# A change to a kernel

A Trainium2 kernel in Tile. Each change is traced through the code before it is run; then its result is given, and at the end why.

## The inputs

The reference program's inputs, by name, type and shape:

~~~text
L0_attn_x: float32 [16, 512, 128]
L0_attn_qkv_w: float32 [384, 128]
L0_attn_qkv_b: float32 [384]
L0_attn_proj_w: float32 [128, 128]
L0_attn_proj_b: float32 [128]
L0_ffn_router_w: float32 [160, 128]
L0_ffn_expert_bias: float32 [160]
L0_ffn_w_gate: float32 [160, 64, 128]
L0_ffn_w_down: float32 [160, 128, 64]
L0_ffn_w_gate_shared: float32 [64, 128]
L0_ffn_w_down_shared: float32 [128, 64]
L0_c: float32 [16, 128]
L0_wmod: float32 [128, 768]
~~~

## The kernel

This version passes the check below. Parts that the changes do not touch are left out, as marked.

~~~python
from contextlib import ExitStack
from itertools import chain
from types import SimpleNamespace
import concourse.bass as bass
import concourse.tile as tile
from concourse import mybir
# ... lines 7 to 12 stand in the diff
PSUM = bass.MemoryType.PSUM
SA, CA, GA, SB, CB, GB = range(6)
NB = 16
S = 512
D = 128
P = 128
NBLK = S // P
H = 16
HD = 8
HP = 32
NG = H * HP // P
# ... lines 24 to 32 stand in the diff
SCALE = HD ** -0.5
OFF = [sum(S - P * a for a in range(i)) for i in range(NBLK + 1)]
@with_exitstack
# ... lines 36 to 43 stand in the diff
    def load_x(eng, b):
        eng.dma_start(
            out=x[:, b * NBLK : (b + 1) * NBLK, :],
            in_=t["x"][b].rearrange("(n p) d -> p n d", p=P),
# ... lines 48 to 77 stand in the diff
    with tc.tile_pool(name="pmod", bufs=1, space=PSUM) as pp, tc.tile_pool(
        name="smod", bufs=1
    ) as sp:
        sc = sp.tile([D, NB], FP)
        nc.scalar.activation(sc, cT, AF.Silu)
        pm = pp.tile([D, 6, NB], FP)
        for k in range(6):
            nc.tensor.matmul(
                pm[:, k, :], lhsT=wmod[:, k * D : (k + 1) * D], rhs=sc, start=True, stop=True
            )
        nc.vector.tensor_copy(mod, pm)
        for k in (CA, CB):
            nc.vector.tensor_scalar(mod[:, k, :], mod[:, k, :], 1.0, None, ALU.add)
        for k in (GA, GB):
            g = mod[:, k, :]
            sign = sp.tile([D, NB], FP)
            nc.vector.tensor_scalar(sign, g, 0.0, 2.0, ALU.is_ge, ALU.mult)
            nc.vector.tensor_scalar(sign, sign, 1.0, None, ALU.subtract)
            mag = sp.tile([D, NB], FP)
            nc.vector.tensor_scalar(mag, g, -1.0, None, ALU.mult)
            nc.vector.tensor_tensor(mag, mag, g, ALU.max)
            nc.vector.tensor_scalar(mag, mag, 0.25, None, ALU.max)
# ... lines 100 to 106 stand in the diff
        nc.vector.bn_aggr(stat[:, n, :], six)
    def invert(stat, sl):
        nc.scalar.activation(stat[:, sl, 1], stat[:, sl, 1], AF.Sqrt, bias=eps)
        nc.vector.reciprocal(stat[:, sl, 1], stat[:, sl, 1])
    def normalized(pool, stat, n):
        xn = pool.tile([P, D], FP, tag="xn", name="xn", bufs=4)
        nc.vector.tensor_scalar(
            xn, x[:, n, :], stat[:, n, 0:1], stat[:, n, 1:2], ALU.subtract, ALU.mult
        )
        return xn
    def first_statistics(blocks):
        for n in range(blocks.start, blocks.stop):
            moments(stat1, n)
# ... lines 120 to 127 stand in the diff
def attention(tc, c, x, mod, statistics, normalization):
    nc = tc.nc
    stat1, stat2 = statistics
    first_statistics, moments, normalized = normalization
    with ExitStack() as ctx:
        sb = ctx.enter_context(tc.tile_pool(name="attn", bufs=2))
        pads = ctx.enter_context(tc.tile_pool(name="pads", bufs=1))
        ps = ctx.enter_context(tc.tile_pool(name="attn_ps", bufs=1, space=PSUM))
        def bank2():
            return ps.tile([P, 2, S], FP, tag="s", name="s", bufs=3)
        kpad = pads.tile([P, NBLK, H, HP], FP, tag="kpad", name="kpad")
        qpads = [
            pads.tile([P, NBLK, H, HP], FP, tag=f"qpad{i}", name=f"qpad{i}") for i in range(2)
        ]
        vpads = [
            pads.tile([P, NBLK, H, HP], FP, tag=f"vpad{i}", name=f"vpad{i}") for i in range(2)
        ]
        for n, pad in enumerate((kpad, qpads[0], vpads[0], qpads[1], vpads[1])):
            (nc.gpsimd if n % 2 else nc.vector).memset(pad, 0.0)
        for pad in (kpad, *vpads):
            nc.gpsimd.memset(pad[:, :, :, HD : HD + 1], 1.0)
        def masked(sc, mask):
            nc.vector.tensor_tensor(sc, sc, mask.unsqueeze(1).broadcast_to([P, 2, P]), ALU.add)
        kTs, qTs = {}, {}
        def prepare(b):
            n0 = b * NBLK
            xns = [normalized(sb, stat1, n0 + j) for j in range(NBLK)]
            yield
            pt = bank2()
            for j in range(NBLK):
                nc.tensor.transpose(pt[:, 0, j * P : (j + 1) * P], xns[j], c.ident)
            hT = sb.tile([D, S], FP, tag="hT", name="hT")
            nc.vector.tensor_scalar(
                hT, pt[:, 0, :], mod[:, CA, b : b + 1], mod[:, SA, b : b + 1], ALU.mult, ALU.add
            )
            yield
            qpad, v = qpads[b % 2], vpads[b % 2]
            for half in range(2):
                js = slice(2 * half, 2 * half + 2)
                pq = bank2()
                for jj in range(2):
                    j = 2 * half + jj
                    nc.tensor.matmul(
                        pq[:, jj, 0 : 3 * D],
                        lhsT=hT[:, j * P : (j + 1) * P],
                        rhs=c.wqkv,
                        start=True,
                        stop=True,
                    )
                qk = sb.tile([P, 2, 2 * H, HD], FP, tag="qk", name="qk")
                nc.vector.tensor_tensor(
                    qk.rearrange("p j h d -> p j (h d)"),
                    pq[:, :, 0 : 2 * D],
                    c.bqkv[:, 0 : 2 * D].unsqueeze(1).broadcast_to([P, 2, 2 * D]),
                    ALU.add,
                )
                nc.vector.tensor_tensor(
                    v[:, js, :, 0:HD],
                    pq[:, :, 2 * D : 3 * D].rearrange("p j (h d) -> p j h d", d=HD),
                    c.bqkv[:, 2 * D : 3 * D]
                    .rearrange("p (h d) -> p h d", d=HD)
                    .unsqueeze(1)
                    .broadcast_to([P, 2, H, HD]),
                    ALU.add,
                )
                yield
                ra = sb.tile([P, 2, 2 * H, HD], FP, tag="ra", name="ra", bufs=1)
                rb = sb.tile([P, 2, 2 * H, HD], FP, tag="rb", name="rb", bufs=1)
                nc.gpsimd.tensor_tensor(
                    ra, qk, c.cos[:, js, :].unsqueeze(2).broadcast_to([P, 2, 2 * H, HD]), ALU.mult
                )
                lo, hi = slice(0, HD // 2), slice(HD // 2, HD)
                for to, of in ((lo, hi), (hi, lo)):
                    nc.vector.tensor_tensor(
                        rb[:, :, :, to],
                        qk[:, :, :, of],
                        c.sin[:, js, to].unsqueeze(2).broadcast_to([P, 2, 2 * H, HD // 2]),
                        ALU.mult,
                    )
                nc.vector.tensor_tensor(
                    qpad[:, js, :, 0:HD], ra[:, :, 0:H, :], rb[:, :, 0:H, :], ALU.add
                )
                nc.gpsimd.tensor_tensor(
                    kpad[:, js, :, 0:HD], ra[:, :, H:, :], rb[:, :, H:, :], ALU.add
                )
                yield
            for g in range(NG):
                kT = kTs[b, g] = sb.tile([P, S], FP, tag="kT", name="kT", bufs=6)
                qT = qTs[b, g] = sb.tile([P, S], FP, tag="qT", name="qT", bufs=5)
                pt = bank2()
                for side, pad in ((0, kpad), (1, qpad)):
                    for j in range(NBLK):
                        nc.tensor.transpose(
                            pt[:, side, j * P : (j + 1) * P],
                            pad[:, j, 4 * g : 4 * g + 4, :].rearrange("p h d -> p (h d)"),
                            c.ident,
                        )
                nc.scalar.copy(kT, pt[:, 0, :])
                nc.vector.tensor_copy(qT, pt[:, 1, :])
                yield
        def maxima(b, g):
            kT, qT, qpad = kTs[b, g], qTs[b, g], qpads[b % 2]
            for j in range(NBLK):
                n = P * (j + 1)
                for pr in range(2):
                    sc = bank2()
                    for a in range(2):
                        r = HP * (2 * pr + a)
                        nc.tensor.matmul(
                            sc[:, a, 0:n],
                            lhsT=qT[r : r + HD, j * P : (j + 1) * P],
                            rhs=kT[r : r + HD, 0:n],
# ... lines 240 to 242 left out
                    masked(sc[:, :, n - P : n], c.mask_q)
                    h = 4 * g + 2 * pr
                    nc.vector.tensor_reduce(
                        qpad[:, j, h : h + 2, HD], sc[:, :, 0:n], AX.X, ALU.max, negate=True
                    )
        def shifted(b, g):
            pt = bank2()
            for j in range(NBLK):
                nc.tensor.transpose(
                    pt[:, 0, j * P : (j + 1) * P],
                    qpads[b % 2][:, j, 4 * g : 4 * g + 4, :].rearrange("p h d -> p (h d)"),
                    c.ident,
                )
            qm = sb.tile([P, S], FP, tag="qm", name="qm")
            nc.scalar.copy(qm, pt[:, 0, :])
            return qm
        def exponentials(b, g, pr, qm):
            kT = kTs[b, g]
            pT = sb.tile([P, 2, OFF[NBLK]], FP, tag="pT", name="pT")
            for i in range(NBLK):
                n = S - P * i
                sc = bank2()
                for a in range(2):
                    r = HP * (2 * pr + a)
                    nc.tensor.matmul(
                        sc[:, a, 0:n],
                        lhsT=kT[r : r + HD + 1, i * P : (i + 1) * P],
                        rhs=qm[r : r + HD + 1, i * P : S],
# ... lines 271 to 273 left out
                masked(sc[:, :, 0:P], c.mask_k)
                nc.scalar.activation(
                    pT[:, :, OFF[i] : OFF[i] + n], sc[:, :, 0:n], AF.Exp, scale=SCALE
                )
            return pT
        def weighted(b, g, pr, pT, av):
            v = vpads[b % 2]
            for i in range(NBLK):
                for a in range(2):
                    r = 2 * pr + a
                    nc.tensor.matmul(
                        av[HP * r : HP * (r + 1), i * P : S],
                        lhsT=v[:, i, 4 * g + r, :],
                        rhs=pT[:, a, OFF[i] : OFF[i + 1]],
                        start=(i == 0),
                        stop=(i == NBLK - 1),
                    )
        def collect(g, av, att):
            avs = sb.tile([P, S], FP, tag="avs", name="avs")
            nc.scalar.copy(avs, av)
            yield
            pt = bank2()
            for j in range(NBLK):
                nc.tensor.transpose(
                    pt[:, 0, j * P : (j + 1) * P], avs[:, j * P : (j + 1) * P], c.ident
                )
            wide = pt[:, 0, :].rearrange("p (j h d) -> p j h d", j=NBLK, d=HP)
            rs = sb.tile([P, NBLK, P // HP], FP, tag="rs", name="rs")
            nc.vector.reciprocal(rs, wide[:, :, :, HD])
            n = HD * P // HP
            nc.vector.tensor_tensor(
                att[:, :, g * n : (g + 1) * n].rearrange("p j (h d) -> p j h d", d=HD),
                wide[:, :, :, 0:HD],
                rs.unsqueeze(3).broadcast_to([P, NBLK, P // HP, HD]),
                ALU.mult,
            )
            yield
        def project(b, att):
            n0 = b * NBLK
            pt = bank2()
            for j in range(NBLK):
                nc.tensor.transpose(pt[:, 0, j * P : (j + 1) * P], att[:, j, :], c.ident)
            aT = sb.tile([D, S], FP, tag="aT", name="aT")
            nc.scalar.copy(aT, pt[:, 0, :])
            yield
            py = bank2()
            nc.tensor.matmul(py[:, 0, :], lhsT=c.wproj, rhs=aT, start=True, stop=True)
            yT = sb.tile([D, S], FP, tag="yT", name="yT")
            nc.vector.tensor_scalar(
                yT, py[:, 0, :], c.bproj, mod[:, GA, b : b + 1], ALU.add, ALU.mult
            )
            yield
            pt = bank2()
            for j in range(NBLK):
                nc.tensor.transpose(
                    pt[:, 0, j * P : (j + 1) * P], yT[:, j * P : (j + 1) * P], c.ident
                )
            xb = x[:, n0 : n0 + NBLK, :]
            nc.vector.tensor_tensor(
                xb, xb, pt[:, 0, :].rearrange("p (j d) -> p j d", d=D), ALU.add
            )
            for j in range(NBLK):
                moments(stat2, n0 + j)
            yield
        drain(prepare(0))
        first_statistics(slice(NBLK, NB * NBLK))
        ending = iter(())
        for b in range(NB):
            coming = prepare(b + 1) if b + 1 < NB else iter(())
            att = sb.tile([P, NBLK, D], FP, tag="att", name="att")
            maxima(b, 0)
            for g in range(NG):
                qm = shifted(b, g)
                if g + 1 < NG:
                    maxima(b, g + 1)
                next(ending, None)
                av = ps.tile([P, S], FP, tag="av", name="av", bufs=2)
                last = None
                for pr in range(2):
                    pT = exponentials(b, g, pr, qm)
                    if last is not None:
                        weighted(b, g, *last, av)
                    last = (pr, pT)
                    next(ending, None)
                    next(coming, None)
                weighted(b, g, *last, av)
                next(coming, None)
                ended = collect(g, av, att)
                next(ended)
                ending = chain(ending, ended)
# ... lines 364 to 397 stand in the diff
                        pl[:, jj, :],
                        lhsT=hT[:, j * P : (j + 1) * P],
                        rhs=c.wrout,
                        start=True,
                        stop=True,
                    )
                nc.vector.tensor_tensor(
                    prob[:, 2 * half : 2 * half + 2, :],
                    pl,
# ... lines 407 to 515 stand in the diff
    import numpy as np
    bf = ml_dtypes.bfloat16
    half = HD // 2
    freqs = np.float32(1.0) / np.float32(10000.0) ** (
        np.arange(half, dtype=np.float32) / np.float32(half)
    )
    angles = np.arange(S, dtype=np.float32)[:, None] * freqs[None, :].astype(np.float32)
    cos, sin = np.cos(angles), np.sin(angles)
    by_block = lambda a: np.ascontiguousarray(
# ... lines 525 to 542 stand in the diff
    import concourse.bacc as bacc
    from concourse.bass_utils import run_bass_kernel_spmd
    a = {k.removeprefix("L0_"): np.asarray(v) for k, v in inputs.items()}
    arrays = {
        "x": a["attn_x"],
        "cT": a["c"].T,
        "wmod": a["wmod"],
        "wqkvT": a["attn_qkv_w"].T,
        "bqkv": a["attn_qkv_b"],
        "wprojT": a["attn_proj_w"].T,
        "bproj": a["attn_proj_b"].reshape(D, 1),
        "wroutT": a["ffn_router_w"].T,
# ... lines 555 to 561 stand in the diff
    nc = bacc.Bacc("TRN2", target_bir_lowering=False, num_devices=1)
    given, aps = {}, {}
    for name, v in arrays.items():
        v = np.ascontiguousarray(v)
        given[f"in_{name}"] = v
        aps[name] = nc.dram_tensor(
            f"in_{name}", v.shape, mybir.dt.from_np(v.dtype), kind="ExternalInput"
        ).ap()
    out = nc.dram_tensor("out", _OUT, FP, kind="ExternalOutput").ap()
    with tile.TileContext(nc) as tc:
        block_kernel(tc, aps, out)
    r = run_bass_kernel_spmd(nc, [given], core_ids=[0])
    return r.results[0]["out"]
~~~

## The check

Each version is built for the chip and then run in the instruction-level simulator with its race detector on. The run must end, and the outputs must be finite and agree with the reference within bounds. A version can fail by a data race, a semaphore race, a deadlock, NaN or inf, wrong values, a read of memory that it has not written, or a refusal by the build. The simulator fills memory that was never written with NaN and refuses most reads of bytes that still belong to an earlier tile. Tile gives a tile its slot at its first write; tiles of one tag take their slots in the order in which the code first writes them, while other ready work may be reordered; a deadlock over slots is found when the kernel is built.

## Change 1, to the kernel above

~~~diff
--- before.py
+++ after.py
@@ -7,6 +7,7 @@
 from concourse._compat import with_exitstack
 FP = mybir.dt.float32
 BF = mybir.dt.bfloat16
+I32 = mybir.dt.int32
 AF = mybir.ActivationFunctionType
 ALU = mybir.AluOpType
 AX = mybir.AxisListType
@@ -24,9 +25,13 @@
 E = 160
 I = 64
 NC = E * I // P
-NT = 4
-ET = E // NT
-CT = ET // 2
+NGR = 4
+GB_ = NB // NGR
+TB = GB_ * NBLK
+TOPK = 8
+NK = TOPK * TB + NC - 1
+FAR = 1e30
+TINY = 1e-30
 EPS = 1e-5
 TOPK_EPS = 1e-9
 ROUTED = 2.5
@@ -36,8 +41,11 @@
 def block_kernel(ctx: ExitStack, tc: tile.TileContext, t: dict, out: bass.AP):
     nc = tc.nc
     const = ctx.enter_context(tc.tile_pool(name="const", bufs=1))
-    def load(name, shape, dt=FP, rows=False):
-        dst = const.tile(shape, dt, tag=name, name=name)
+    stats = ctx.enter_context(tc.tile_pool(name="stats", bufs=4))
+    early = ExitStack()
+    early_pool = early.enter_context(tc.tile_pool(name="early", bufs=1))
+    def load(name, shape, dt=FP, rows=False, pool=const):
+        dst = pool.tile(shape, dt, tag=name, name=name)
         nc.sync.dma_start(out=dst, in_=t[name].partition_broadcast(P) if rows else t[name])
         return dst
     x = const.tile([P, NB * NBLK, D], FP, tag="x", name="x")
@@ -48,30 +56,44 @@
         )
     load_x(nc.gpsimd, 0)
     cT = load("cT", [D, NB])
-    wmod = load("wmod", [D, 6 * D])
+    wmod = load("wmod", [D, 6 * D], pool=early_pool)
     c = SimpleNamespace(
         ident=load("ident", [P, P]),
-        wqkv=load("wqkvT", [D, 3 * D]),
-        bqkv=load("bqkv", [P, 3 * D], rows=True),
-        cos=load("cos", [P, NBLK, HD]),
-        sin=load("sin", [P, NBLK, HD]),
-        mask_q=load("mask_q", [P, P]),
-        mask_k=load("mask_k", [P, P]),
+        wqkv=load("wqkvT", [D, 3 * D], pool=early_pool),
+        bqkv=load("bqkv", [P, 3 * D], rows=True, pool=early_pool),
+        cos=load("cos", [P, NBLK, HD], pool=early_pool),
+        sin=load("sin", [P, NBLK, HD], pool=early_pool),
+        mask_q=load("mask_q", [P, P], pool=early_pool),
+        mask_k=load("mask_k", [P, P], pool=early_pool),
     )
     for b in range(1, NB):
         load_x(nc.sync if b % 2 else nc.gpsimd, b)
-    c.wproj = load("wprojT", [D, D])
+    c.wproj = load("wprojT", [D, D], pool=early_pool)
     c.bproj = load("bproj", [D, 1])
-    c.identb = load("identb", [P, P], BF)
     c.wrout = load("wroutT", [D, E])
     c.bias_e = load("bias_e", [P, E], rows=True)
     c.wgs = load("wgsT", [D, I])
     c.wds = load("wdsT", [I, D])
-    c.sel = load("sel", [3 * ET, CT, P], BF)
-    c.wg = const.tile([D, NC, P], FP, tag="wg", name="wg")
+    c.bias_p = load("bias_p", [NC, 2])
+    c.onesb = load("onesb", [P, P], BF)
+    c.ones = load("ones", [P, 1])
+    c.earlier = load("earlier", [P, P], BF)
+    c.pairs = load("pairs", [NC, 2, NC])
+    c.spread = load("spread", [NC, 2, E])
+    c.blocks = load("blocks", [P, NK])
+    c.slots = load("slots", [P, NK])
+    c.wg = const.tile([D, NC, P + 2], FP, tag="wg", name="wg")
     for k in range(8):
         sl = slice(k * NC // 8, (k + 1) * NC // 8)
         nc.gpsimd.dma_start(out=c.wg[:, sl, :], in_=t["wgT"][:, sl, :])
+    xg = [tc.dram_tile([NK * P, D], FP, name=f"xg{i}") for i in range(2)]
+    yg = [tc.dram_tile([NK * P, D], FP, name=f"yg{i}") for i in range(2)]
+    zeros = early_pool.tile([P, 1, D], FP, tag="zeros", name="zeros")
+    nc.gpsimd.memset(zeros, 0.0)
+    for rows in xg:
+        view = rows.rearrange("(p n) d -> p n d", p=P)
+        for k in range(0, NK, 23):
+            nc.sync.dma_start(out=view[:, k : k + 23, :], in_=zeros.broadcast_to([P, 23, D]))
     eps = const.tile([P, 1], FP, tag="eps", name="eps")
     nc.vector.memset(eps, EPS)
     mod = const.tile([D, 6, NB], FP, tag="mod", name="mod")
@@ -100,7 +122,6 @@
             nc.vector.tensor_tensor(g, sign, mag, ALU.mult)
     stat1 = const.tile([P, NB * NBLK, 2], FP, tag="stat1", name="stat1")
     stat2 = const.tile([P, NB * NBLK, 2], FP, tag="stat2", name="stat2")
-    stats = ctx.enter_context(tc.tile_pool(name="stats", bufs=4))
     def moments(stat, n):
         six = stats.tile([P, 6], FP, tag="six", name="six")
         nc.vector.bn_stats(six, x[:, n, :])
@@ -120,8 +141,9 @@
         invert(stat1, blocks)
     first_statistics(slice(0, NBLK))
     attention(tc, c, x, mod, (stat1, stat2), (first_statistics, moments, normalized))
+    early.close()
     invert(stat2, slice(0, NB * NBLK))
-    experts(tc, c, t["wdT"], x, mod, stat2, normalized, out)
+    experts(tc, c, t, x, mod, stat2, (xg, yg), out)
 def drain(steps):
     for _ in steps:
         pass
@@ -364,34 +386,67 @@
             drain(coming)
             ending = chain(ending, project(b, att))
         drain(ending)
-def experts(tc, c, wdT, x, mod, stat2, normalized, out):
+def experts(tc, c, t, x, mod, stat2, slots, out):
     nc = tc.nc
-    LAG = 2
     with ExitStack() as ctx:
-        wp = ctx.enter_context(tc.tile_pool(name="wd", bufs=1))
+        wp = ctx.enter_context(tc.tile_pool(name="moew", bufs=1))
+        gp = ctx.enter_context(tc.tile_pool(name="group", bufs=2))
         sb = ctx.enter_context(tc.tile_pool(name="moe", bufs=2))
         ps = ctx.enter_context(tc.tile_pool(name="moe_ps", bufs=2, space=PSUM))
+        def bank(shape=None, dt=FP):
+            return ps.tile(shape or [P, S], dt, tag="m", name="m", bufs=4)
         wd = wp.tile([P, NC, D], FP, tag="wd", name="wd")
         for k in range(8):
             sl = slice(k * NC // 8, (k + 1) * NC // 8)
-            nc.sync.dma_start(out=wd[:, sl, :], in_=wdT[:, sl, :])
-        hTs, cTs = {}, {}
-        def route(b):
-            n0 = b * NBLK
-            xns = [normalized(sb, stat2, n0 + j) for j in range(NBLK)]
-            yield
-            pt = ps.tile([P, S], FP, tag="m", name="pt")
-            for j in range(NBLK):
-                nc.tensor.transpose(pt[:, j * P : (j + 1) * P], xns[j], c.ident)
-            hT = sb.tile([D, S], FP, tag="hT", name="hT")
-            hTs[b] = hT
-            nc.vector.tensor_scalar(
-                hT, pt, mod[:, CB, b : b + 1], mod[:, SB, b : b + 1], ALU.mult, ALU.add
-            )
-            yield
+            nc.sync.dma_start(out=wd[:, sl, :], in_=t["wdT"][:, sl, :])
+        class Group:
+            def __init__(self, g):
+                self.g = g
+                self.h = gp.tile([P, TB, D], FP, tag="h", name="h")
+                self.gate = gp.tile([P, GB_, D], FP, tag="gate", name="gate")
+                self.scale = gp.tile([P, TB], FP, tag="scale", name="scale")
+                self.idx = gp.tile([P, TB, 8], I32, tag="idx", name="idx")
+                self.shift = gp.tile([P, NK, 2], FP, tag="shift", name="shift")
+                self.pid = gp.tile([1, NK], I32, tag="pid", name="pid")
+                self.m = gp.tile([P, TB, E], BF, tag="m", name="m", bufs=1)
+                self.before = gp.tile([P, TB + 1, E], BF, tag="before", name="before", bufs=1)
+                self.xg, self.yg = (pair[g % 2] for pair in slots)
+        def route(gr, i):
+            b = gr.g * GB_ + i
+            n0, t0 = b * NBLK, i * NBLK
+            h = gr.h[:, t0 : t0 + NBLK, :]
+            pr = bank()
+            for n, kind in enumerate((SB, CB, GB)):
+                nc.tensor.matmul(
+                    pr[:, n * D : (n + 1) * D],
+                    lhsT=mod[:, kind, b : b + 1].broadcast_to([D, P]),
+                    rhs=c.ident,
+                    start=True,
+                    stop=True,
+                )
+            row = sb.tile([P, 2, D], FP, tag="row", name="row")
+            nc.scalar.copy(row.rearrange("p n d -> p (n d)"), pr[:, 0 : 2 * D])
+            nc.scalar.copy(gr.gate[:, i, :], pr[:, 2 * D : 3 * D])
+            for j in range(NBLK):
+                nc.vector.tensor_scalar(
+                    h[:, j, :],
+                    x[:, n0 + j, :],
+                    stat2[:, n0 + j, 0:1],
+                    stat2[:, n0 + j, 1:2],
+                    ALU.subtract,
+                    ALU.mult,
+                )
+            wide = [P, NBLK, D]
+            nc.vector.tensor_tensor(h, h, row[:, 1:2, :].broadcast_to(wide), ALU.mult)
+            nc.vector.tensor_tensor(h, h, row[:, 0:1, :].broadcast_to(wide), ALU.add)
+            pt = bank()
+            for j in range(NBLK):
+                nc.tensor.transpose(pt[:, j * P : (j + 1) * P], h[:, j, :], c.ident)
+            hT = sb.tile([D, S], FP, tag="hT", name="hT", bufs=1)
+            nc.scalar.copy(hT, pt)
             prob = sb.tile([P, NBLK, E], FP, tag="prob", name="prob", bufs=1)
             for half in range(2):
-                pl = ps.tile([P, 2, E], FP, tag="m", name="pl")
+                pl = bank([P, 2, E])
                 for jj in range(2):
                     j = 2 * half + jj
                     nc.tensor.matmul(
@@ -407,109 +462,276 @@
                     c.bias_e.unsqueeze(1).broadcast_to([P, 2, E]),
                     ALU.add,
                 )
-                yield
             nc.scalar.activation(prob, prob, AF.Sigmoid)
-            top = sb.tile([P, NBLK, 8], FP, tag="top", name="top", bufs=1)
-            marked = sb.tile([P, NBLK, E], FP, tag="marked", name="marked", bufs=1)
+            top = sb.tile([P, NBLK, 8], FP, tag="top", name="top")
             for j in range(NBLK):
                 nc.vector.max(top[:, j, :], prob[:, j, :])
                 nc.vector.match_replace(
-                    out=marked[:, j, :],
+                    out=prob[:, j, :],
                     in_to_replace=top[:, j, :],
                     in_values=prob[:, j, :],
                     imm_value=-1.0,
                 )
-            yield
-            rs = sb.tile([P, NBLK], FP, tag="rs", name="rs", bufs=1)
+            m = gr.m[:, t0 : t0 + NBLK, :]
+            nc.vector.tensor_scalar(m, prob, 0.0, None, ALU.is_lt)
+            if i == 0:
+                nc.gpsimd.memset(gr.before[:, 0, :], 0.0)
+            for j in range(NBLK):
+                nc.vector.tensor_tensor(
+                    gr.before[:, t0 + j + 1, :], gr.before[:, t0 + j, :], m[:, j, :], ALU.add
+                )
+            rs = gr.scale[:, t0 : t0 + NBLK]
             nc.vector.tensor_reduce(rs, top, AX.X, ALU.add)
             nc.vector.tensor_scalar(rs, rs, TOPK_EPS, None, ALU.add)
             nc.vector.reciprocal(rs, rs)
-            comb = sb.tile([P, NBLK, E], FP, tag="comb", name="comb", bufs=1)
-            nc.vector.scalar_tensor_tensor(comb, marked, 0.0, prob, ALU.is_lt, ALU.mult)
-            for j in range(NBLK):
+            nc.vector.tensor_scalar(rs, rs, ROUTED, None, ALU.mult)
+            ph = bank()
+            nc.tensor.matmul(ph[:I, :], lhsT=c.wgs, rhs=hT, start=True, stop=True)
+            us = sb.tile([I, S], FP, tag="us", name="us", bufs=1)
+            nc.scalar.activation(us, ph[:I, :], AF.Silu)
+            py = bank()
+            for j in range(NBLK):
+                nc.tensor.matmul(
+                    py[:, j * D : (j + 1) * D],
+                    lhsT=us[:, j * P : (j + 1) * P],
+                    rhs=c.wds,
+                    start=True,
+                    stop=True,
+                )
+            sh = sb.tile([P, NBLK, D], FP, tag="sh", name="sh", bufs=1)
+            nc.vector.tensor_tensor(
+                sh,
+                py.rearrange("p (j d) -> p j d", d=D),
+                gr.gate[:, i : i + 1, :].broadcast_to(wide),
+                ALU.mult,
+            )
+            xb = x[:, n0 : n0 + NBLK, :]
+            nc.vector.tensor_tensor(xb, xb, sh, ALU.add)
+        def place(gr):
+            pc = bank([NC, 2])
+            for a in range(2):
+                nc.tensor.matmul(
+                    pc[:, a : a + 1],
+                    lhsT=gr.before[:, TB, :].rearrange("p (k a) -> p a k", a=2)[:, a, :],
+                    rhs=c.onesb[:, 0:1],
+                    start=True,
+                    stop=True,
+                )
+            num = gp.tile([NC, 6], FP, tag="num", name="num", bufs=1)
+            whole = gp.tile([NC, 1], I32, tag="whole", name="whole", bufs=1)
+            nc.vector.tensor_copy(num[:, 0:1], pc[:, 0:1])
+            nc.vector.tensor_tensor(num[:, 1:2], num[:, 0:1], pc[:, 1:2], ALU.add)
+            nc.vector.tensor_scalar(whole, num[:, 1:2], float(P - 1), None, ALU.add)
+            nc.vector.tensor_scalar(whole, whole, 7, None, ALU.arith_shift_right)
+            nc.vector.tensor_copy(num[:, 2:3], whole)
+            pe = bank([NC, 2])
+            for a in range(2):
+                nc.tensor.matmul(
+                    pe[:, a : a + 1],
+                    lhsT=c.pairs[:, a, :],
+                    rhs=num[:, 2:3],
+                    start=True,
+                    stop=True,
+                )
+            edge = gp.tile([NC, 2], FP, tag="edge", name="edge", bufs=1)
+            nc.vector.tensor_copy(edge, pe)
+            nc.vector.tensor_scalar(num[:, 3:4], edge[:, 0:1], float(P), None, ALU.mult)
+            nc.vector.tensor_tensor(num[:, 4:5], num[:, 0:1], num[:, 3:4], ALU.add)
+            nc.vector.tensor_tensor(num[:, 5:6], num[:, 1:2], num[:, 3:4], ALU.add)
+            pb = bank([P, E])
+            for n, col in enumerate((3, 0)):
+                nc.tensor.matmul(
+                    pb,
+                    lhsT=num[:, col : col + 1].broadcast_to([NC, P]),
+                    rhs=c.spread[:, n, :],
+                    start=(n == 0),
+                    stop=(n == 1),
+                )
+            first = gp.tile([P, E], FP, tag="first", name="first", bufs=1)
+            nc.vector.tensor_scalar(first, pb, 1.0, None, ALU.add)
+            ended = gp.tile([NC, NK], FP, tag="ended", name="ended", bufs=1)
+            nc.vector.tensor_scalar(ended, c.blocks[:NC, :], edge[:, 1:2], None, ALU.is_ge)
+            of = gp.tile([NC, NK], FP, tag="of", name="of", bufs=1)
+            nc.vector.tensor_scalar(of, c.blocks[:NC, :], edge[:, 0:1], None, ALU.is_ge)
+            nc.vector.tensor_tensor(of, of, ended, ALU.subtract)
+            pp = bank([1, NK])
+            nc.tensor.matmul(pp, lhsT=c.ones[:NC, :], rhs=ended, start=True, stop=True)
+            nc.vector.tensor_scalar(gr.pid, pp, float(NC - 1), None, ALU.min)
+            lim = gp.tile([P, 2, NK], FP, tag="lim", name="lim", bufs=1)
+            for a in range(2):
+                pl = bank([P, NK])
+                nc.tensor.matmul(
+                    pl,
+                    lhsT=num[:, 4 + a : 5 + a].broadcast_to([NC, P]),
+                    rhs=of,
+                    start=True,
+                    stop=True,
+                )
+                nc.vector.tensor_tensor(lim[:, a, :], pl, c.slots, ALU.is_gt)
+            nc.vector.tensor_tensor(lim[:, 1, :], lim[:, 1, :], lim[:, 0, :], ALU.subtract)
+            nc.vector.tensor_scalar(lim, lim, 1.0, FAR, ALU.subtract, ALU.mult)
+            for a in range(2):
+                pl = bank([P, NK])
+                nc.tensor.matmul(
+                    pl,
+                    lhsT=c.bias_p[:, a : a + 1].broadcast_to([NC, P]),
+                    rhs=of,
+                    start=True,
+                    stop=True,
+                )
+                nc.vector.tensor_tensor(gr.shift[:, :, a], pl, lim[:, a, :], ALU.add)
+            for u in range(TB // 2):
+                pk = bank([P, 2, E])
+                for jj in range(2):
+                    j = 2 * u + jj
+                    for w, r in ((c.onesb, gr.before), (c.earlier, gr.m)):
+                        nc.tensor.matmul(
+                            pk[:, jj, :],
+                            lhsT=w,
+                            rhs=r[:, j, :],
+                            start=(r is gr.before),
+                            stop=(r is gr.m),
+                        )
+                key = sb.tile([P, 2, E], FP, tag="key", name="key", bufs=1)
+                nc.vector.tensor_tensor(
+                    key, pk, first.unsqueeze(1).broadcast_to([P, 2, E]), ALU.add
+                )
+                nc.vector.tensor_tensor(key, key, gr.m[:, 2 * u : 2 * u + 2, :], ALU.mult)
+                eight = sb.tile([P, 2, 8], FP, tag="eight", name="eight")
+                for jj in range(2):
+                    nc.vector.max(eight[:, jj, :], key[:, jj, :])
                 nc.vector.tensor_scalar(
-                    comb[:, j, :], comb[:, j, :], rs[:, j : j + 1], ROUTED, ALU.mult, ALU.mult
-                )
-            yield
-            parts = sb.tile([P, NBLK * NT, 3, ET], BF, tag="parts", name="parts", bufs=1)
-            rest = comb.rearrange("p j (t e) -> p (j t) e", e=ET)
-            nc.vector.tensor_copy(parts[:, :, 0, :], rest)
-            nc.vector.tensor_tensor(rest, rest, parts[:, :, 0, :], ALU.subtract)
-            nc.vector.tensor_copy(parts[:, :, 1, :], rest)
-            nc.vector.tensor_tensor(parts[:, :, 2, :], rest, parts[:, :, 1, :], ALU.subtract)
-            yield
-            cT = sb.tile([3 * ET, NT, S], BF, tag="cT", name="cT")
-            cTs[b] = cT
-            for q in range(NT):
-                pc = ps.tile([3 * ET, S], BF, tag="m", name="pc")
-                for j in range(NBLK):
-                    nc.tensor.transpose(
-                        pc[:, j * P : (j + 1) * P],
-                        parts[:, j * NT + q, :, :].rearrange("p k e -> p (k e)"),
-                        c.identb,
+                    gr.idx[:, 2 * u : 2 * u + 2, :], eight, 1.0, None, ALU.subtract
+                )
+                for jj in range(2):
+                    j = 2 * u + jj
+                    for k in range(8):
+                        s = nc.gpsimd.indirect_dma_start(
+                            out=gr.xg[:, :],
+                            out_offset=bass.IndirectOffsetOnAxis(
+                                ap=gr.idx[:, j, k : k + 1], axis=0
+                            ),
+                            in_=gr.h[:, j, :],
+                            in_offset=None,
+                        ).ins
+                        tc.declare_no_dep(
+                            s, group=f"scatter{gr.g}", reason="every slot is written once"
+                        )
+                        tc.add_to_no_dep_group(f"scatter{gr.g}", s)
+        def compute(gr, q):
+            n = min(4, NK - 4 * q)
+            xs = sb.tile([P, 4, D], FP, tag="xs", name="xs", bufs=3)
+            nc.sync.dma_start(
+                out=xs[:, :n, :],
+                in_=gr.xg[4 * q * P : (4 * q + n) * P, :].rearrange("(n p) d -> p n d", p=P),
+            )
+            pt = bank()
+            for j in range(n):
+                nc.tensor.transpose(pt[:, j * P : (j + 1) * P], xs[:, j, :], c.ident)
+            xT = sb.tile([P, S], FP, tag="xT", name="xT")
+            nc.vector.tensor_copy(xT[:, : n * P], pt[:, : n * P])
+            pids = [
+                nc.values_load(
+                    gr.pid[0:1, 4 * q + j : 4 * q + j + 1],
+                    engines=[mybir.EngineType.PE],
+                    min_val=0,
+                    max_val=NC - 1,
+                    skip_runtime_bounds_check_because="it counts pairs, and is clipped",
+                )
+                for j in range(n)
+            ]
+            pu = ps.tile([P, 4, 256], FP, tag="u", name="u", bufs=2)
+            for j in range(n):
+                nc.tensor.matmul(
+                    pu[:, j, 0 : P + 2],
+                    lhsT=xT[:, j * P : (j + 1) * P],
+                    rhs=c.wg[:, bass.ds(pids[j], 1), :].rearrange("p o n -> p (o n)"),
+                    start=True,
+                    stop=True,
+                )
+            z = sb.tile([P, 4, 2], FP, tag="z", name="z", bufs=3)
+            zi = sb.tile([P, 4, 2], FP, tag="zi", name="zi", bufs=3)
+            nc.vector.tensor_tensor(
+                z[:, :n, :], pu[:, :n, P : P + 2], gr.shift[:, 4 * q : 4 * q + n, :], ALU.add
+            )
+            nc.vector.tensor_scalar(zi[:, :n, :], z[:, :n, :], 0.0, TINY, ALU.is_equal, ALU.mult)
+            nc.vector.tensor_tensor(pu[:, :n, P : P + 2], z[:, :n, :], zi[:, :n, :], ALU.add)
+            nc.vector.reciprocal(zi[:, :n, :], pu[:, :n, P : P + 2])
+            u = sb.tile([P, 4, P + 2], FP, tag="su", name="su", bufs=2)
+            nc.scalar.activation(u[:, :n, :], pu[:, :n, 0 : P + 2], AF.Silu)
+            nc.vector.tensor_tensor(zi[:, :n, :], zi[:, :n, :], u[:, :n, P : P + 2], ALU.mult)
+            hw = u[:, :n, 0:P].rearrange("p n (a i) -> p n a i", a=2)
+            nc.vector.tensor_tensor(
+                hw,
+                hw,
+                zi[:, :n, :].unsqueeze(3).broadcast_to([P, n, 2, I]),
+                ALU.mult,
+            )
+            pt = bank()
+            for j in range(n):
+                nc.tensor.transpose(
+                    pt[:, j * P : (j + 1) * P], u[:, j, 0:P], c.ident
+                )
+            hwT = sb.tile([P, S], FP, tag="hwT", name="hwT")
+            nc.scalar.copy(hwT[:, : n * P], pt[:, : n * P])
+            py = bank()
+            for j in range(n):
+                nc.tensor.matmul(
+                    py[:, j * D : (j + 1) * D],
+                    lhsT=hwT[:, j * P : (j + 1) * P],
+                    rhs=wd[:, bass.ds(pids[j], 1), :].rearrange("p o n -> p (o n)"),
+                    start=True,
+                    stop=True,
+                )
+            y = sb.tile([P, 4, D], FP, tag="y", name="y")
+            (nc.vector.tensor_copy if q % 3 else nc.scalar.copy)(
+                y[:, :n, :].rearrange("p n d -> p (n d)"), py[:, : n * D]
+            )
+            nc.sync.dma_start(
+                out=gr.yg[4 * q * P : (4 * q + n) * P, :].rearrange("(n p) d -> p n d", p=P),
+                in_=y[:, :n, :],
+            )
+        def combine(gr, i):
+            b = gr.g * GB_ + i
+            n0, t0 = b * NBLK, i * NBLK
+            o = sb.tile([P, NBLK, D], FP, tag="o", name="o", bufs=1)
+            for j in range(NBLK):
+                got = sb.tile([P, 8, D], FP, tag="got", name="got")
+                for k in range(8):
+                    nc.gpsimd.indirect_dma_start(
+                        out=got[:, k, :],
+                        out_offset=None,
+                        in_=gr.yg[:, :],
+                        in_offset=bass.IndirectOffsetOnAxis(
+                            ap=gr.idx[:, t0 + j, k : k + 1], axis=0
+                        ),
                     )
-                nc.scalar.copy(cT[:, q, :], pc)
-                yield
-        def finish(b, acc):
-            n0 = b * NBLK
-            oT = sb.tile([D, S], FP, tag="oT", name="oT")
-            nc.vector.tensor_scalar(oT, acc, mod[:, GB, b : b + 1], None, ALU.mult)
-            yield
-            pt = ps.tile([P, S], FP, tag="m", name="pt")
-            for j in range(NBLK):
-                nc.tensor.transpose(pt[:, j * P : (j + 1) * P], oT[:, j * P : (j + 1) * P], c.ident)
-            o = sb.tile([P, NBLK, D], FP, tag="o", name="o")
-            nc.vector.tensor_tensor(
-                o,
-                x[:, n0 : n0 + NBLK, :],
-                pt.rearrange("p (j d) -> p j d", d=D),
-                ALU.add,
-            )
+                s = sb.tile([P, D], FP, tag="s", name="s")
+                nc.vector.tensor_reduce(s, got.rearrange("p k d -> p d k"), AX.X, ALU.add)
+                nc.vector.scalar_tensor_tensor(
+                    o[:, j, :],
+                    s,
+                    gr.scale[:, t0 + j : t0 + j + 1],
+                    gr.gate[:, i, :],
+                    ALU.mult,
+                    ALU.mult,
+                )
+            nc.vector.tensor_tensor(o, o, x[:, n0 : n0 + NBLK, :], ALU.add)
             nc.sync.dma_start(out=out[b].rearrange("(n p) d -> p n d", p=P), in_=o)
-            yield
-        def up(b, k):
-            m = I if k < 0 else P
-            ph = ps.tile([P, S], FP, tag="ph", name="ph")
-            w = c.wgs if k < 0 else c.wg[:, k, :]
-            nc.tensor.matmul(ph[:m, :], lhsT=w, rhs=hTs[b], start=True, stop=True)
-            h = sb.tile([P, S], FP, tag="h", name="h", bufs=4)
-            nc.scalar.activation(h[:m, :], ph[:m, :], AF.Silu)
-            if k >= 0:
-                pc = ps.tile([P, S], FP, tag="cb", name="cb")
-                nc.tensor.matmul(
-                    pc, lhsT=c.sel[:, k % CT, :], rhs=cTs[b][:, k // CT, :], start=True, stop=True
-                )
-                nc.vector.tensor_tensor(h, h, pc, ALU.mult)
-            return h
-        def down(acc, k, h):
-            m = I if k < 0 else P
-            nc.tensor.matmul(
-                acc,
-                lhsT=c.wds if k < 0 else wd[:, k, :],
-                rhs=h[:m, :],
-                start=(k < 0),
-                stop=(k == NC - 1),
-            )
-        drain(route(0))
-        ending = iter(())
-        for b in range(NB):
-            coming = route(b + 1) if b + 1 < NB else iter(())
-            acc = ps.tile([D, S], FP, tag="acc", name="acc")
-            waiting = []
-            for k in range(-1, NC):
-                waiting.append((k, up(b, k)))
-                if len(waiting) > LAG:
-                    down(acc, *waiting.pop(0))
-                if k in (2, 5):
-                    next(ending, None)
-                if k >= 20 and k % 4 == 0:
-                    next(coming, None)
-            for one in waiting:
-                down(acc, *one)
-            drain(ending)
-            drain(coming)
-            ending = finish(b, acc)
-        drain(ending)
+        def arrive(g):
+            gr = Group(g)
+            for i in range(GB_):
+                route(gr, i)
+            place(gr)
+            return gr
+        groups = [arrive(0)]
+        for g in range(NGR):
+            if g + 1 < NGR:
+                groups.append(arrive(g + 1))
+            for q in range((NK + 3) // 4):
+                compute(groups[g], q)
+            for i in range(GB_):
+                combine(groups[g], i)
 _OUT = (NB, S, D)
 def _constants():
     import ml_dtypes
@@ -525,18 +747,25 @@
         a.reshape(NBLK, P, HD).transpose(1, 0, 2).astype(np.float32)
     )
     above = np.triu(np.ones((P, P), np.float32), k=1) * np.float32(-1e30)
-    sel = np.zeros((3, ET, CT, P), np.float32)
-    for k in range(CT):
-        sel[:, 2 * k, k, :I] = 1.0
-        sel[:, 2 * k + 1, k, I:] = 1.0
+    pair, expert = np.arange(NC), np.arange(E)
+    slot, block = np.arange(P), np.arange(NK)
     return {
         "cos": by_block(np.concatenate([cos, cos], -1)),
         "sin": by_block(np.concatenate([-sin, sin], -1)),
         "ident": np.eye(P, dtype=np.float32),
-        "identb": np.eye(P, dtype=np.float32).astype(bf),
+        "onesb": np.ones((P, P), bf),
+        "ones": np.ones((P, 1), np.float32),
+        "earlier": np.triu(np.ones((P, P)), k=1).astype(bf),
+        "pairs": np.stack(
+            [pair[:, None] < pair[None, :], pair[:, None] <= pair[None, :]], 1
+        ).astype(np.float32),
+        "spread": np.stack(
+            [pair[:, None] == expert // 2, (pair[:, None] == expert // 2) & (expert % 2 == 1)], 1
+        ).astype(np.float32),
+        "blocks": np.tile(block.astype(np.float32), (P, 1)),
+        "slots": (slot[:, None] + P * block[None, :]).astype(np.float32),
         "mask_q": above,
         "mask_k": above.T,
-        "sel": sel.reshape(3 * ET, CT, P).astype(bf),
     }
 def kernel(**inputs):
     import numpy as np
@@ -555,7 +784,14 @@
         "bias_e": a["ffn_expert_bias"],
         "wgsT": a["ffn_w_gate_shared"].T,
         "wdsT": a["ffn_w_down_shared"].T,
-        "wgT": a["ffn_w_gate"].transpose(2, 0, 1).reshape(D, NC, P),
+        "bias_p": a["ffn_expert_bias"].reshape(NC, 2),
+        "wgT": np.concatenate(
+            [
+                a["ffn_w_gate"].transpose(2, 0, 1).reshape(D, NC, P),
+                a["ffn_router_w"].T.reshape(D, NC, 2),
+            ],
+            -1,
+        ),
         "wdT": a["ffn_w_down"].transpose(0, 2, 1).reshape(NC, P, D).transpose(1, 0, 2),
     }
     arrays |= _constants()
~~~

### Trace

1. Hunks in order.
 - Constants: `I32`, `NGR=4`, `GB_=4`, `TB=16`, `TOPK=8`, `NK=8*16+80-1=207`, `FAR`, `TINY`.
 - Pools: `stats` moves up; a new `early` pool takes `wmod`, `wqkvT`, `bqkv`, `cos`, `sin`, the masks, `wprojT` and `zeros`. It closes after attention.
 - Loads: `bias_p`, `onesb`, `ones`, `earlier`, `pairs`, `spread`, `blocks`, `slots` come; `identb` and `sel` go. `wg` widens to 130 columns.
 - DRAM tiles `xg`, `yg`, two each of [26496, 128]; `xg` is zeroed.
 - `experts` is rewritten: `Group`, `route`, `place`, `compute`, `combine`, `arrive`. PSUM tags are `m` (4 bufs) and `u` (2 bufs).
 - Host arrays follow.

2. Does SBUF hold during attention? `const`: x 32768, wg 41600, the rest about 8256 with 32-byte padding, so 82624. `stats` 128. `early`: 3072+1536+1536+128+128+1024+512+512 = 8448. `pads`: 5*8192 = 40960. `attn`: xn 2048, hT 4096, qk 4096, ra and rb 4096, kT 12288, qT 10240, qm 4096, pT 20480, avs 4096, rs 128, att 4096, aT 4096, yT 4096 = 77952. The sum is 210112 bytes. The Trainium skill's SBUF page gives about 208 KiB usable. It fits by about 2700.

3. Does SBUF hold in `experts`? `const` and `stats` 82752; wd 40960. `group`: h 16384, gate 4096, scale 128, idx 1024, shift 3328, pid 1664, m 5120, before 5440, num/whole/edge 96, first 640, ended 832, of 832, lim 1664 = 41248. `moe`: row 2048, hT 2048, prob 2560, top 256, us 2048, sh 2048, key 1280, eight 128, xs 6144, xT 4096, z and zi 192, su 4160, hwT 4096, y 4096, o 2048, got 8192, s 1024 = 46464. The sum is 211424, which leaves about 1400 bytes. `early.close()` is what makes room. `early` opens after `const` and `stats`, and the attention pools shut before it, so the closing order nests.

4. PSUM: `m` is at most 2048 bytes, 4 banks; `u` is [P,4,256] fp32, 4096 bytes, 2 banks times 2. That is exactly 8. `pu[:, j, 0 : P + 2]` starts at 1024*j and spans 520 bytes, so it never crosses a bank.

5. Does any `start=True` wipe an open sum? In `pk`, block jj=0 runs `onesb`/`before` with start, then `earlier`/`m` with stop; only then does jj=1 start. The PSUM page says a start clears bits, not data, over the bank, and column block 0 takes no later add. `pb` opens with n=0 and closes with n=1. All others in `experts` are single matmuls. Closed.

6. Are the slot counts right? A group has 2048 tokens and 16384 choices. Padded blocks number at most floor((16384+80*127)/128) = 207 = NK. `whole` is (count+127)>>7 in int32. `pairs[:, 0]` gives the exclusive sum and `pairs[:, 1]` the inclusive one. `spread` gives each expert 128*edge, plus the even expert's count when odd. `key` adds the rank: `before[:, j]` summed over partitions plus `triu(k=1)`, the tokens p'<p. All are integers of at most 26496, with bf16 entries of at most 16. First = +1 keeps the key positive, `m` zeroes the other 152 experts, `max` takes the eight, and subtracting 1 gives rows 0..26495. No index is out of range.

7. Does `before` read unwritten bytes? At i=0 the memset writes row 0; row t0+j+1 comes from row t0+j. Trip i=0 writes 1..4, i=3 writes 13..16, and `place` reads row TB=16. Closed. `m` comes from `prob < 0`: sigmoid is never negative, and `match_replace` writes -1 in eight places. Its in-place output has the same access pattern as its input, and the statistics read only `top`.

8. Which block uses which weights? `ended` counts inclusive edges at or below the block; the sum is the pair index, clipped to 79. `of` is one for exactly the owning pair. Blocks past the last have `of`=0, limits 0, both masks false. `pid` is on one partition, written for all 207 columns. The PE loads it, and `wg` and `wd` are sliced along the free dimension, never by partition.

9. Can masking yield NaN? `lim` becomes (0-1)*1e30 = -1e30 or 0. For a masked half z is about -1e30, `is_equal` gives 0, the reciprocal is -1e-30, Silu gives a zero, and the product is 0. For z=0 the value is TINY=1e-30, whose reciprocal is 1e30, and Silu gives 5e-31; the product is 0.5, the right sigmoid. The rows multiplied by zero must be finite: `xg` is zeroed in steps of 23, 9*23=207, all columns. Groups 2 and 3 meet finite stale rows. Closed.

10. Does the algebra match? z is h·router plus `bias_p`, the same sum that `route` sends to Sigmoid; silu(z)/z is that sigmoid. `scale` is 2.5/(sum+1e-9). `combine` multiplies by gate and adds x, to which `route` already added gate*shared. `row` is mod transposed through `ident`, with index 0 = SB and 1 = CB, applied as multiply by row 1 and add row 0. `wgT` appends router columns 2k, 2k+1, matching the bias reshape.

11. Are `compute` tiles partly unwritten? q runs 0..51; q=51 has n=3, rows 26112..26495. Every use is cut by `:n` or `: n * P`; u's columns 128:130 are rewritten by DVE before Silu. That PSUM write is fp32, as the PSUM page requires, with both inputs in SBUF. All `yg` rows are written, so each gather finds data.

12. Slots: order is arrive 0, arrive 1, compute and combine 0, arrive 2. Does arrive(2) need group 0's `gate`, `idx` or `scale` while they wait? `combine(groups[g], i)` for g=0 is written before `arrive(2)`, so two slots suffice. `m` and `before` have one slot; `place(0)` finishes its reads before `route` of group 1 in code order. No cycle.

13. Could the scatters race? `declare_no_dep` lifts ordering among one group's scatters only, since the tag is `scatter{gr.g}`. The rows are distinct by step 6, so no two write the same bytes. Zeroing before, reads in `compute` and reuse by group g+2 lie outside the group and remain Tile's dependencies. How the detector treats the annotated whole-tensor output is not printed; this stays a residual risk.

14. Operands: no GpSimd instruction touches PSUM; the DMAs on Pool are indirect, which the DMA page allots to GpSimd. No VectorE instruction takes two PSUM tensors. Broadcast `lhsT` operands step 0 along the free dimension. Each of K=80, 64, 128 starts at partition 0. Reductions write fp32.

15. Weighing: no certain fault was found. The riskiest access is the unordered scatter into `xg`; it closes on unique rows from `key` and `eight`. The next is the SBUF margin of about 1400 bytes. The forecast is that this version passes, with a small chance of a race report on the scatters or a space refusal.

Verdict before the run: it passes the check (chance of passing: 77 in 100).

### Result

The version passed the check. It also gave the right result on a Trainium2 chip.

## Why change 1 passed

A near version produced NaN or inf:

~~~text
NonfiniteError: xg0_9816 has 2176 nan elements, 3.3203125%
~~~

From that version to this one:

~~~diff
--- before.py
+++ after.py
@@ -87,4 +87,12 @@
         sl = slice(k * NC // 8, (k + 1) * NC // 8)
         nc.gpsimd.dma_start(out=c.wg[:, sl, :], in_=t["wgT"][:, sl, :])
+    xg = [tc.dram_tile([NK * P, D], FP, name=f"xg{i}") for i in range(2)]
+    yg = [tc.dram_tile([NK * P, D], FP, name=f"yg{i}") for i in range(2)]
+    zeros = early_pool.tile([P, 1, D], FP, tag="zeros", name="zeros")
+    nc.gpsimd.memset(zeros, 0.0)
+    for rows in xg:
+        view = rows.rearrange("(p n) d -> p n d", p=P)
+        for k in range(0, NK, 23):
+            nc.sync.dma_start(out=view[:, k : k + 23, :], in_=zeros.broadcast_to([P, 23, D]))
     eps = const.tile([P, 1], FP, tag="eps", name="eps")
     nc.vector.memset(eps, EPS)
@@ -136,5 +144,5 @@
     early.close()
     invert(stat2, slice(0, NB * NBLK))
-    experts(tc, c, t, x, mod, stat2, normalized, out)
+    experts(tc, c, t, x, mod, stat2, (xg, yg), out)
 def drain(steps):
     for _ in steps:
@@ -379,5 +387,5 @@
             ending = chain(ending, project(b, att))
         drain(ending)
-def experts(tc, c, t, x, mod, stat2, normalized, out):
+def experts(tc, c, t, x, mod, stat2, slots, out):
     nc = tc.nc
     with ExitStack() as ctx:
@@ -392,6 +400,4 @@
             sl = slice(k * NC // 8, (k + 1) * NC // 8)
             nc.sync.dma_start(out=wd[:, sl, :], in_=t["wdT"][:, sl, :])
-        xg = [tc.dram_tile([NK * P, D], FP, name=f"xg{i}") for i in range(2)]
-        yg = [tc.dram_tile([NK * P, D], FP, name=f"yg{i}") for i in range(2)]
         class Group:
             def __init__(self, g):
@@ -405,5 +411,5 @@
                 self.m = gp.tile([P, TB, E], BF, tag="m", name="m", bufs=1)
                 self.before = gp.tile([P, TB + 1, E], BF, tag="before", name="before", bufs=1)
-                self.xg, self.yg = xg[g % 2], yg[g % 2]
+                self.xg, self.yg = (pair[g % 2] for pair in slots)
         def route(gr, i):
             b = gr.g * GB_ + i
~~~

The place most likely to break is the padding of `xg`. `place` rounds each pair's slots up to blocks of 128, the scatters write only the chosen slots, and `compute` loads whole blocks of `gr.xg` into `xs`. The slots between a pair's last choice and its block end have no writer except the zeroing loop `nc.sync.dma_start(out=view[:, k : k + 23, :], in_=zeros.broadcast_to([P, 23, D]))`. Nine strips of 23 cover all 207 columns of both buffers.

The near version had no such loop and allocated the buffers inside `experts`. Its message names `xg0` with 2176 nan elements, 3.3203125%. That makes 65536 elements in all, which is 4*128*128, the load of one full `compute` trip; 2176 is 17 rows of 128. So a block load met 17 slots that no scatter had written. The rule, that the simulator fills memory that was never written with NaN, is the check's own.

Later groups are covered too: groups 2 and 3 reuse the buffers, whose padding holds zeros or older finite rows. The two limit masks then give such slots factors of zero, and `idx` never points at them, so finite content is harmless.

The trace in hindsight. Step 9 decided it: it asked whether the masked rows are finite and closed that with the zeroing, "9*23=207, all columns". Step 6 supports it with unique rows and at most 207 blocks; recounted, 26544/128 is 207.375, whose floor is 207. The sums of steps 2 and 3, 210112 and 211424 bytes, recount the same.

Step 14 is false in one clause: "the DMAs on Pool are indirect". `nc.gpsimd.dma_start(out=c.wg[:, sl, :]` and half of the `load_x` calls are plain copies on Pool, which is legal.

Step 13 rested on a guess about `declare_no_dep`, whose code is not printed. The pass settles its doubt about a race report, and the space margin of about 1400 bytes was enough. It names no second fault.

To carry over. When a change scatters rows into padded DRAM blocks and later loads whole blocks, check who writes the padding slots before the first load, even where a mask discards their results.
